# A change to a kernel

A Trainium2 kernel in raw Bass. Each change is traced through the code before it is run; then its result is given, and at the end why.

## The inputs

From the reference program:

~~~python
kernel_name = 'mk_sandwich_d2_jaxref_r8_f50fb9'
~~~

The reference program's inputs, by name, type and shape:

~~~text
L0_attn_hidden_states: float32 [4, 256, 512]
L0_attn_in_proj_w: float32 [512, 2048]
L0_attn_conv_w: float32 [1024, 4]
L0_attn_conv_b: float32 [1024]
L0_attn_x_proj_w: float32 [64, 1024]
L0_attn_dt_proj_w: float32 [1024, 32]
L0_attn_dt_bias: float32 [1024]
L0_attn_A_log: float32 [1024, 16]
L0_attn_D_param: float32 [1024]
L0_attn_out_proj_w: float32 [512, 1024]
L0_attn_dt_ln_w: float32 [32]
L0_attn_B_ln_w: float32 [16]
L0_attn_C_ln_w: float32 [16]
L0_ffn_W_base: float32 [512, 512]
L0_ffn_b_base: float32 [512]
L0_ffn_W_gate: float32 [8, 512]
L0_ffn_W_thr: float32 [512]
L0_ffn_b_thr: float32 [1]
L0_ffn_A_w: float32 [8, 16, 512]
L0_ffn_B_w: float32 [8, 512, 16]
L1_attn_norm_w: float32 [512]
L1_attn_in_proj_w: float32 [18560, 512]
L1_attn_conv_w: float32 [10240, 4]
L1_attn_conv_b: float32 [10240]
L1_attn_dt_bias: float32 [128]
L1_attn_A_log: float32 [128]
L1_attn_Dp: float32 [128]
L1_attn_gnorm_w: float32 [8192]
L1_attn_out_proj_w: float32 [512, 8192]
L1_ffn_w1: float32 [1792, 512]
L1_ffn_w1_scale: float32 [14, 4]
L1_ffn_w3: float32 [1792, 512]
L1_ffn_w3_scale: float32 [14, 4]
L1_ffn_w2: float32 [512, 1792]
L1_ffn_w2_scale: float32 [4, 14]
~~~

## The kernel

This version passes the check below. Parts that the changes do not touch are left out, as marked.

~~~python
from contextlib import ExitStack
import concourse.bass as bass
from concourse import mybir
F32 = mybir.dt.float32
F32R = mybir.dt.float32r
ALU = mybir.AluOpType
ACT = mybir.ActivationFunctionType
AX_X = mybir.AxisListType.X
P = 128
BATCH, SEQ, DM = 4, 256, 512
TOK = BATCH * SEQ
MT = TOK // P
KD = DM // P
HALF = 512
# ... lines 15 to 17 left out
DIN, NST, RNK, TAPS = 1024, 16, 32, 4
# ... lines 19 to 24 left out
NHEAD, HP, NG, NS = 128, 64, 8, 128
# ... lines 26 to 29 left out
INTER, QB, FP8_MAX, Q_EPS = 1792, 128, 448.0, 1e-12
FC = INTER // (2 * QB)
C_ID, C_MASK, C_BLK, C_INV, C_ONE = 0, 128, 384, 448, 449
C_N = 450
class Chain:
    def __init__(self, eng, sem, base=0):
        self.eng, self.sem, self.base, self.n = eng, sem, base, 0
# ... lines 37 to 40 left out
    def wait(self, n=None):
        self.eng.wait_ge(self.sem, self.base + (self.n if n is None else n))
# ... lines 43 to 49 left out
def build(nc, I, out):
    with ExitStack() as top:
        sems = {}
        def sem(name):
            if name not in sems:
                sems[name] = top.enter_context(nc.semaphore(name))
            return sems[name]
# ... lines 57 to 64 left out
        bc_dram = nc.dram_tensor("bc_rows", [2 * NST, TOK], F32, kind="Internal").ap()
# ... lines 66 to 73 left out
        def norm_stage(tag, x, o, load_x, xT, rms, keep, quant=False):
            with scope() as c:
# ... lines 76 to 97 left out
                with nc.Block() as block:
# ... lines 99 to 114 left out
                    def _(dve):
# ... lines 116 to 153 left out
                        if rms:
                            for m in range(MT):
                                dve.tensor_tensor_reduce(sq[:], h[:, m, :], h[:, m, :], 1.0, 0.0, ALU.mult,
# ... lines 157 to 162 left out
                            for m in range(MT):
                                dve.tensor_scalar(h2[:, m, :], h[:, m, :], rs[:, m:m + 1], None,
                                                  ALU.mult).then_inc(s_h, 1)
                            dve.wait_ge(s_x, 16 * ((MT if load_x else 0) + 1))
                        if quant:
                            hq = h[:].rearrange("p m (b k) -> p (m b) k", k=QB)
                            fl = lambda a: a[:].rearrange("p m b -> p (m b)")
                            ch.link(dve.tensor_reduce(fl(qa), hq, AX_X, ALU.max, apply_absolute_value=True))
                            ch.link(dve.tensor_scalar(fl(qs), fl(qa), 1.0 / FP8_MAX, Q_EPS, ALU.mult, ALU.add))
                            ch.link(dve.reciprocal(fl(qr), fl(qs)))
                            for m in range(MT):
                                for b in range(KD):
                                    i = dve.tensor_scalar(h[:, m, b * QB:(b + 1) * QB], h[:, m, b * QB:(b + 1) * QB],
                                                          qr[:, m, b:b + 1], qs[:, m, b:b + 1], ALU.mult, ALU.mult)
                                i.then_inc(s_h, 1)
                        norm_counts["chain"] += ch.n
                        for m in range(MT):
                            dve.wait_ge(s_hi, m0 + m + 1)
                            src = tb[m][:].rearrange("p (k t) -> p k t", k=KD)
                            hi = xT[0][:, :, m * P:(m + 1) * P]
                            lo = xT[1][:, :, m * P:(m + 1) * P]
                            if rms:
                                for k in range(KD):
                                    i = dve.scalar_tensor_tensor(
                                        out=lo[:, k, :], in0=src[:, k, :], scalar=nw[:, k:k + 1],
                                        in1=hi[:, k, :].bitcast(F32), op0=ALU.mult, op1=ALU.subtract)
                            else:
                                i = dve.tensor_tensor(lo, src, hi.bitcast(F32), ALU.subtract)
                            i.then_inc(s_lo, 1)
                    @block.scalar
                    def _(act):
# ... lines 194 to 203 left out
                        for m in range(MT):
                            act.wait_ge(s_t, m0 + m + 1)
                            src = tb[m][:].rearrange("p (k t) -> p k t", k=KD)
                            hi = xT[0][:, :, m * P:(m + 1) * P]
                            if rms:
                                for k in range(KD):
                                    i = act.activation(hi[:, k, :], src[:, k, :], ACT.Copy, scale=nw[:, k:k + 1])
                            else:
                                i = act.activation(hi, src, ACT.Copy)
# ... lines 213 to 232 left out
        with scope() as c0:
            o = sb(c0, "o1", [P, MT, DM])
            with scope() as c1:
                xc = sb(c1, "xc", [P, CD, TOK])
                sz = sb(c1, "sz", [P, CD, TOK])
                with scope() as cdt:
# ... lines 239 to 245 left out
                    scan_params(nc, sem, sb, banks, I, xc, dt, cst, eps, bc_dram)
                    selective_scan(nc, sem, sb, banks, I, xc, dt, ident, bc_dram)
# ... lines 248 to 289 left out
def conv_half(dve, ch, cv, src, w, b):
    c3 = cv.rearrange("p (b t) -> p b t", t=SEQ)
    s3 = src.rearrange("p (b t) -> p b t", t=SEQ)
    ch.link(dve.tensor_scalar(cv, src, w[:, TAPS - 1:TAPS], b, ALU.mult, ALU.add))
    for s in range(1, TAPS):
        i = dve.scalar_tensor_tensor(out=c3[:, :, s:], in0=s3[:, :, :SEQ - s], scalar=w[:, TAPS - 1 - s:TAPS - s],
                                     in1=c3[:, :, s:], op0=ALU.mult, op1=ALU.add)
# ... lines 297 to 301 left out
def scan_in_proj(nc, sem, sb, banks, I, xT, xc, sz):
    with ExitStack() as c:
        ws = [sb(c, f"ip_ws{i}", [P, KD, 2 * P]) for i in range(2)]
# ... lines 305 to 308 left out
        cv = [sb(c, f"ip_cv{i}", [P, HALF]) for i in range(NH)]
# ... lines 310 to 314 left out
        with nc.Block() as block:
            @block.sync
            def _(sp):
                sp.dma_start(cw[:], I["conv_w0"]).then_inc(s_tab, 16)
                sp.dma_start(cb[:], I["conv_b0"]).then_inc(s_tab, 16)
                with sp.Fori(0, CD // 2) as i:
                    for q in range(2):
                        sp.wait_ge(s_lo, i * 2 + (q + 1))
                        sp.dma_start(ws[q][:], rows3(I["w_in0"][bass.ds(i * 2 + q, 1)])).then_inc(s_w[q], 16)
            @block.gpsimd
            def _(pool):
                pool.sem_inc(s_lo, 2)
                with pool.Fori(0, CD // 2) as i:
                    for q in range(2):
# ... lines 329 to 331 left out
                        pool.tensor_scalar(wh[q][:], ws[q][:], 1.0, 0.0, ALU.mult, ALU.add).then_inc(s_hi, 1)
                        pool.wait_ge(s_hi, i * 2 + (q + 1))
                        pool.tensor_tensor(wl[q][:], ws[q][:], wh[q][:].bitcast(F32), ALU.subtract
                                           ).then_inc(s_lo, 1)
            @block.tensor
            def _(pe):
                pe.sem_inc(s_proj, 8)
                with pe.Fori(0, CD // 2) as i:
                    for q in range(2):
                        pe.wait_ge(s_lo, i * 2 + (q + 3))
                        for j in range(4):
                            pe.wait_ge(s_cv if j < 2 else s_sz, i * 4 + (2 * q + j % 2 + 1))
                            n0 = P * (j // 2)
                            t0 = HALF * (j % 2)
                            for k in range(KD):
                                last = mm3(pe, pb[4 * q + j][:],
                                           (wh[q][:, k, n0:n0 + P], wl[q][:, k, n0:n0 + P]),
                                           (xT[0][:, k, t0:t0 + HALF], xT[1][:, k, t0:t0 + HALF]),
                                           k == 0, k == KD - 1)
                            last.then_inc(s_proj, 1)
            @block.vector
            def _(dve):
                dve.sem_inc(s_cv, 4)
                dve.wait_ge(s_tab, 32)
                with dve.Fori(0, CD // 2) as i:
                    ch = Chain(dve, s_ch, i * (4 * links))
                    for q in range(2):
                        for j in range(2):
                            dve.wait_ge(s_proj, i * 8 + (4 * q + j + 9))
                            dve.wait_ge(s_sx, i * 4 + (2 * q + j + 1))
                            conv_half(dve, ch, cv[j][:], pb[4 * q + j][:],
                                      cw[:, bass.ds(i * 2 + q, 1), :].rearrange("p a k -> p (a k)"),
                                      cb[:, bass.ds(i * 2 + q, 1)]).then_inc(s_cv, 1)
            @block.scalar
            def _(act):
                act.sem_inc(s_sx, 2)
                act.sem_inc(s_sz, 4)
                with act.Fori(0, CD // 2) as i:
                    for q in range(2):
                        for j in range(2):
                            act.wait_ge(s_cv, i * 4 + (2 * q + j + 5))
                            act.wait_ge(s_tab, 32)
                            act.activation(xc[:, bass.ds(i * 2 + q, 1), j * HALF:(j + 1) * HALF],
                                           cv[j][:].unsqueeze(1), ACT.Silu).then_inc(s_sx, 1)
                        for j in range(2):
                            act.wait_ge(s_proj, i * 8 + (4 * q + j + 11))
                            act.wait_ge(s_tab, 32)
                            act.activation(sz[:, bass.ds(i * 2 + q, 1), j * HALF:(j + 1) * HALF],
                                           pb[4 * q + 2 + j][:].unsqueeze(1), ACT.Silu).then_inc(s_sz, 1)
def scan_params(nc, sem, sb, banks, I, xc, dt, cst, eps, bc_dram):
    with ExitStack() as c:
        R = RNK + 2 * NST
# ... lines 384 to 396 left out
        s_in, s_pp, s_cp, s_sq, s_ss = sem("sp_in"), sem("sp_proj"), sem("sp_copied"), sem("sp_sq"), sem("sp_sums")
        s_sd, s_rs, s_bcn, s_out = sem("sp_sd"), sem("sp_rs"), sem("sp_normed"), sem("sp_bc_out")
        s_pd, s_act, s_ln, s_dt = sem("sp_dtproj"), sem("sp_act"), sem("sp_ln"), sem("sp_dt")
        with nc.Block() as block:
            @block.sync
            def _(sp):
                for t, n in ((xp, "x_proj"), (dp, "dt_proj"), (db, "dt_bias0"), (lw, "ln_w0")):
                    sp.dma_start(t[:], I[n]).then_inc(s_in, 16)
                sp.wait_ge(s_bcn, 2)
                sp.dma_start(bc_dram, bcn[RNK:R, :]).then_inc(s_out, 16)
                sp.wait_ge(s_out, 16)
            @block.tensor
            def _(pe):
                pe.wait_ge(s_in, 64)
                for h in range(NH):
                    for k in range(CD):
                        i = pe.matmul(pp[h][0:R, :], xp[:, k, :], xc[:, k, h * HALF:(h + 1) * HALF],
                                      start=k == 0, stop=k == CD - 1)
                    i.then_inc(s_pp, 1)
                for h in range(NH):
                    pe.wait_ge(s_sq, h + 1)
                    pe.matmul(pq[h][0:R, :], cst[0:R, C_BLK:C_BLK + R], sq[:, h * HALF:(h + 1) * HALF],
                              start=True, stop=True).then_inc(s_ss, 1)
                pe.wait_ge(s_bcn, 2)
                for k in range(CD):
                    for h in range(NH):
# ... lines 423 to 425 left out
                        pe.matmul(pd[n % 4][:], dp[:, k * P:(k + 1) * P], bcn[0:RNK, h * HALF:(h + 1) * HALF],
                                  start=True, stop=True).then_inc(s_pd, 1)
            @block.vector
            def _(dve):
                for h in range(NH):
                    dve.wait_ge(s_pp, h + 1)
                    dve.tensor_copy(p0[:, h * HALF:(h + 1) * HALF], pp[h][0:R, :]).then_inc(s_cp, 1)
                for h in range(NH):
                    t = slice(h * HALF, (h + 1) * HALF)
# ... lines 435 to 437 left out
                    dve.scalar_tensor_tensor(out=bcn[:, t], in0=p0[:, t], scalar=lw[:, 0:1], in1=rs[:, t],
                                             op0=ALU.mult, op1=ALU.mult).then_inc(s_bcn, 1)
# ... lines 440 to 444 left out
            def _(act):
                for h in range(NH):
                    t = slice(h * HALF, (h + 1) * HALF)
                    act.wait_ge(s_cp, h + 1)
                    act.activation(sq[:, t], p0[:, t], ACT.Square).then_inc(s_sq, 1)
                act.wait_ge(s_in, 64)
                for h in range(NH):
                    t = slice(h * HALF, (h + 1) * HALF)
# ... lines 453 to 455 left out
                for k in range(CD):
                    for h in range(NH):
                        t = slice(h * HALF, (h + 1) * HALF)
# ... lines 459 to 462 left out
                act.wait_ge(s_act, 4 * CD)
                for k in range(CD):
                    act.activation(dt[:, k, :], dt[:, k, :], ACT.Exp, scale=-1.0).then_inc(s_act, 1)
                for k in range(CD):
                    act.wait_ge(s_act, 4 * CD + k + 1)
                    act.activation(dt[:, k, :], dt[:, k, :], ACT.Ln, bias=eps[:, 3:4]).then_inc(s_ln, 1)
def selective_scan(nc, sem, sb, banks, I, xc, dt, ident, bc_dram):
    RA = 4
    with ExitStack() as c:
        bcb = sb(c, "ss_bc", [P, 2 * NST, HALF])
        al = sb(c, "ss_al", [P, CD, NST])
        na = sb(c, "ss_na", [P, CD, NST])
        dd = sb(c, "ss_d", [P, CD])
        dg = sb(c, "ss_dg", [P, P])
        dbx = [sb(c, f"ss_dbx{i}", [P, HALF]) for i in range(2)]
        hh = [sb(c, f"ss_h{i}", [P, HALF]) for i in range(RA)]
        pr = [sb(c, f"ss_pr{i}", [P, HALF]) for i in range(2)]
# ... lines 480 to 490 stand in the diff
            body(CD - 1, True)
        with nc.Block() as block:
            @block.sync
            def _(sp):
# ... lines 495 to 506 stand in the diff
                act.activation(al[:], al[:], ACT.Exp).then_inc(s_a, 1)
                act.wait_ge(s_a, 1)
                act.activation(na[:], al[:], ACT.Copy, scale=-1.0).then_inc(s_a, 1)
                act.wait_ge(s_a, 2)
                act.wait_ge(s_z, RA)
                for half in range(NH):
                    t = slice(half * HALF, (half + 1) * HALF)
                    def decay(k, n):
                        act.wait_ge(s_h, k * NST + (half * UH + n + 1))
                        act.wait_ge(s_a, 2)
                        src = dt[:, bass.ds(k, 1), t].rearrange("p a (b t) -> p (a b) t", t=SEQ)
                        act.activation(da[n % RA][:].rearrange("p (b t) -> p b t", t=SEQ)[:, :, 1:],
                                       src[:, :, 1:], ACT.Exp,
                                       scale=na[:, bass.ds(k, 1), n:n + 1].rearrange("p a n -> p (a n)")
                                       ).then_inc(s_da, 1)
                    def diag(k):
                        act.activation(dg[:], ident, ACT.Copy, scale=dd[:, bass.ds(k, 1)]).then_inc(s_dg, 1)
                    def body(k, last):
                        for n in range(RA, NST):
                            decay(k, n)
                        if not last:
                            for n in range(RA):
                                decay(k + 1, n)
                        act.wait_ge(s_y, (k + half * CD) * (NST + 1) + (2 + NST + 1))
                        act.activation(xc[:, bass.ds(k, 1), t], yb[:].unsqueeze(1), ACT.Copy).then_inc(s_fin, 1)
                        if not last:
                            diag(k + 1)
                    diag(0)
                    for n in range(RA):
                        decay(0, n)
                    tiles(act, body)
                act.wait_ge(s_fin, NH * CD)
            @block.vector
            def _(dve):
                dve.sem_inc(s_h, RA)
                for i in range(RA):
                    dve.memset(da[i][:].rearrange("p (b t) -> p b t", t=SEQ)[:, :, 0:1], 0.0).then_inc(s_z, 1)
                dve.wait_ge(s_in, 32)
                for half in range(NH):
# ... lines 546 to 551 stand in the diff
                        dve.wait_ge(s_dbx, k * NST + half * UH) if half or not isinstance(k, int) else None
                        dve.tensor_tensor(u[:], flat(dt), flat(xc), ALU.mult).then_inc(s_u, 1)
                    def body(k, last):
                        base = k * NST + half * UH
                        for n in range(NST):
                            if n + 1 < NST:
                                inputs(k, n + 1)
                            elif not last:
                                dve.wait_ge(s_u, k + (half * CD + 2))
                                inputs(k + 1, 0)
                            dve.wait_ge(s_dbx, base + (n + 1))
                            dve.wait_ge(s_da, base + (n + 1))
                            dve.wait_ge(s_pr, base + (n + 1))
                            dve.tensor_tensor_scan(hh[n % RA][:], da[n % RA][:], dbx[n % 2][:], 0.0,
                                                   ALU.mult, ALU.add).then_inc(s_h, 1)
                            if n == NST - 2 and not last:
# ... lines 568 to 585 stand in the diff
            @block.tensor
            def _(pe):
                pe.sem_inc(s_y, 2)
                for half in range(NH):
                    t = slice(half * HALF, (half + 1) * HALF)
                    with pe.Fori(0, CD) as k:
                        base = k * NST + half * UH
                        pe.wait_ge(s_dg, k + (half * CD + 1))
                        pe.matmul(yb[:], dg[:], xc[:, bass.ds(k, 1), t].rearrange("p a t -> p (a t)"),
                                  start=True, stop=False).then_inc(s_y, 1)
                        for n in range(NST):
                            pe.wait_ge(s_pr, base + (RA + n + 1))
                            pe.matmul(yb[:], ident, pr[n % 2][:], start=False, stop=n == NST - 1
                                      ).then_inc(s_y, 1)
def scan_out_proj(nc, sem, sb, banks, I, xc, sz, o):
    with ExitStack() as c:
        wo = sb(c, "op_w", [P, CD, DM])
        wh = sb(c, "op_wh", [P, CD, DM], F32R)
# ... lines 604 to 609 left out
        with nc.Block() as block:
# ... lines 611 to 645 left out
            def _(dve):
                def gated(k):
                    dve.tensor_tensor(xc[:, k, :], xc[:, k, :], sz[:, k, :], ALU.mult).then_inc(s_y, 1)
# ... lines 649 to 658 left out
def experts(nc, sem, sb, banks, I, xT, o, ident):
    with ExitStack() as c:
        N2 = NE * ER + GW
        N = DM + N2
        ws = sb(c, "ex_ws", [P, KD, N])
# ... lines 664 to 681 left out
        def last(a):
            return a[:].unsqueeze(2)
        with nc.Block() as block:
            @block.sync
            def _(sp):
                sp.dma_start(ws[:], I["w_ex"]).then_inc(s_w, 16)
                sp.dma_start(bb[:], I["b_base"].partition_broadcast(P).rearrange("p a n -> p (a n)")
                             ).then_inc(s_b, 16)
                sp.dma_start(bt[:], I["b_thr"].partition_broadcast(P).rearrange("p a n -> p (a n)")
# ... lines 691 to 693 left out
            def _(act):
                act.wait_ge(s_w, 16)
                for k in range(KD):
                    act.activation(wh[:, k, :], ws[:, k, :], ACT.Copy).then_inc(s_hi, 1)
# ... lines 698 to 705 left out
            def _(pe):
# ... lines 707 to 715 left out
                def base(m, stop):
# ... lines 717 to 720 left out
                for m in range(4):
                    base(m, False)
# ... lines 723 to 729 left out
                for m in range(MT):
                    if m >= 4:
                        pe.wait_ge(s_o, m - 3)
                        base(m, False)
# ... lines 734 to 737 left out
            def _(dve):
                for k in range(KD):
                    dve.wait_ge(s_hi, k + 1)
                    dve.tensor_tensor(wl[:, k, :], ws[:, k, :], wh[:, k, :].bitcast(F32), ALU.subtract
# ... lines 742 to 750 left out
                dve.tensor_tensor(e[:], g, last(mx).to_broadcast(bc), ALU.subtract).then_inc(s_d, 1)
                dve.wait_ge(s_e, 2)
                ch.link(dve.tensor_reduce(sm[:], e[:], AX_X, ALU.add))
                ch.mark(dve.tensor_scalar(th[:], th[:], MAX_THR, None, ALU.mult))
                ch.link(dve.reciprocal(sm[:], sm[:]))
                ch.link(dve.tensor_tensor(e[:], e[:], last(sm).to_broadcast(bc), ALU.mult))
                ch.link(dve.tensor_tensor(e[:], e[:], last(th).to_broadcast(bc), ALU.subtract))
# ... lines 758 to 762 left out
                ch.link(dve.tensor_tensor(e[:], e[:], last(sm).to_broadcast(bc), ALU.mult))
                for m in range(MT):
                    hv = hg[:, m, 0:NE * ER].rearrange("p (e r) -> p e r", r=ER)
                    ev = e[:, m, :].unsqueeze(2).to_broadcast([P, NE, ER])
                    dve.scalar_tensor_tensor(out=hv, in0=hv, scalar=MOE_SCALE, in1=ev, op0=ALU.mult,
                                             op1=ALU.mult).then_inc(s_hw, 1)
# ... lines 769 to 779 left out
def mixer_steps(nc, sem, sb, banks, I, xT, cst, eps, acs_dram, nacs, dtT):
    ident = cst[:, C_ID:C_ID + P]
    with ExitStack() as c:
        ws = sb(c, "st_ws", [P, KD, P])
# ... lines 784 to 799 left out
        s_in, s_hi, s_lo, s_p, s_act, s_ch, s_go = (sem("st_in"), sem("st_hi"), sem("st_lo"), sem("st_proj"),
# ... lines 801 to 803 left out
        with nc.Block() as block:
            @block.sync
            def _(sp):
                sp.dma_start(ws[:], I["w_dt1"]).then_inc(s_in, 16)
                sp.dma_start(db[:], I["dt_bias1"]).then_inc(s_in, 16)
                sp.dma_start(al[:], I["a_log1"]).then_inc(s_in, 16)
# ... lines 810 to 819 left out
            def _(pe):
                pe.wait_ge(s_lo, 1)
                for h in range(NH):
                    t = slice(h * HALF, (h + 1) * HALF)
# ... lines 824 to 827 left out
                for src, s_ready, dst in ((dt, s_dt, pt), (acs, s_acs, pa)):
                    pe.wait_ge(s_ready, 1)
                    for m in range(MT):
                        i = pe.transpose(dst[m // 4][:, (m % 4) * P:(m % 4 + 1) * P], src[:, m * P:(m + 1) * P], ident)
# ... lines 832 to 834 left out
            def _(act):
                act.wait_ge(s_in, 48)
                act.activation(wh[:], ws[:], ACT.Copy).then_inc(s_hi, 1)
                for h in range(NH):
                    t = slice(h * HALF, (h + 1) * HALF)
# ... lines 840 to 854 left out
            def _(dve):
                dve.wait_ge(s_in, 48)
                dve.wait_ge(s_hi, 1)
                dve.tensor_tensor(wl[:], ws[:], wh[:].bitcast(F32), ALU.subtract).then_inc(s_lo, 1)
# ... lines 859 to 862 left out
                ch.link(dve.tensor_scalar(da[:], dt[:], na[:, 0:1], None, ALU.mult))
                dve.wait_ge(s_go, 2)
                dve.tensor_tensor_scan(acs[:], go[:], da[:], 0.0, ALU.mult, ALU.add).then_inc(s_acs, 1)
# ... lines 866 to 872 left out
def mixer_groups(nc, sem, sb, banks, I, xT, acc, cst, eps, acs_dram, nacs, dtT):
# ... lines 874 to 877 left out
    with ExitStack() as c:
        ws = [sb(c, f"mg_ws{i}", [P, KD, 2 * P]) for i in range(2)]
# ... lines 880 to 887 left out
        cv = [sb(c, f"mg_cv{i}", [P, HALF]) for i in range(NH)]
# ... lines 889 to 908 left out
        py = banks(c, "mg_py", 2)
# ... lines 910 to 920 left out
        CVG = 4 + 2 * PAIRS
# ... lines 922 to 925 left out
        with nc.Block() as block:
            @block.sync
            def _(sp):
                for t, n in ((cwh, "cwh1"), (cbh, "cbh1"), (cwc, "cwc1"), (cbc, "cbc1"), (dp, "d_1"), (gn, "gn_1")):
                    sp.dma_start(t[:], I[n]).then_inc(s_tab, 16)
                def load_w(q, w, n_lo):
                    sp.wait_ge(s_lo, n_lo)
                    sp.dma_start(ws[q][:], rows3(I["w_in1"][bass.ds(w, 1)])).then_inc(s_w[q], 16)
                sp.dma_start(ws[0][:], I["w_in1"][0]).then_inc(s_w[0], 16)
                sp.dma_start(ws[1][:], I["w_in1"][2]).then_inc(s_w[1], 16)
                sp.wait_ge(s_lo, 4)
                sp.dma_start(ws[0][:], I["w_in1"][1]).then_inc(s_w[0], 16)
                with sp.Fori(0, NG) as g:
                    w0 = g * PS + 1
                    for q in range(PAIRS):
                        par = q % 2
                        p = g * PAIRS + q
                        sp.wait_ge(s_seg, p * U + U)
                        sp.dma_start(rows[par][:].bitcast(F32), acs_dram[:, bass.ds(p * 2, 2), :]).then_inc(s_row[par], 16)
                        sp.wait_ge(s_wog, p + 1)
                        sp.dma_start(wos[par][:], I["w_out1"][bass.ds(p, 1)].rearrange("a p n -> (a p) n")
                                     ).then_inc(s_wo[par], 16)
# ... lines 948 to 951 left out
            def _(pool):
                pool.sem_inc(s_lo, 3)
                pool.sem_inc(s_sqt, 1)
                def split(q, w, n_proj, landed):
# ... lines 956 to 958 left out
                    pool.tensor_scalar(wh[q][:], ws[q][:], 1.0, 0.0, ALU.mult, ALU.add).then_inc(s_hi, 1)
                    pool.wait_ge(s_hi, w + 1)
                    pool.tensor_tensor(wl[q][:], ws[q][:], wh[q][:].bitcast(F32), ALU.subtract).then_inc(s_lo, 1)
# ... lines 962 to 964 left out
                with pool.Fori(0, NG) as g:
# ... lines 966 to 969 left out
                    for q in range(PAIRS):
# ... lines 971 to 982 left out
                        pool.tensor_tensor(sq[:], yv, yv, ALU.mult).then_inc(s_sqt, 1)
# ... lines 984 to 987 left out
            def _(pe):
# ... lines 989 to 994 left out
                chunks = [[0, 1, 2], [3], [4], [5], [6], [7], [], []]
                def proj(q, j, ks):
                    t0 = HALF * (j % 2)
                    n0 = P * (j // 2)
                    for k in ks:
                        i = mm3(pe, pb[j][:], (wh[q][:, k, n0:n0 + P], wl[q][:, k, n0:n0 + P]),
                                (xT[0][:, k, t0:t0 + HALF], xT[1][:, k, t0:t0 + HALF]), k == 0, k == KD - 1)
# ... lines 1002 to 1006 left out
                with pe.Fori(0, NG) as g:
# ... lines 1008 to 1020 left out
                    with pe.Fori(0, PAIRS // 2) as qq:
                        for par in range(2):
                            q = qq * 2 + par
# ... lines 1024 to 1041 left out
                            def turn(h):
# ... lines 1043 to 1045 left out
                                for m in range(4):
                                    mt = 4 * h + m
                                    i = pe.transpose(tb[:, m * P:(m + 1) * P], hT[par][:, mt * P:(mt + 1) * P], ident)
                                i.then_inc(s_t, 1)
                            def chunk(n):
# ... lines 1051 to 1058 left out
                                proj(1 - par, j, range(2 * (n % 2), 2 * (n % 2) + 2))
                            for u in range(U):
                                b, hh = u // 2, u % 2
                                if u == 0:
                                    pe.wait_ge(s_row[par], g * 64 + (qq * 16 + 16))
                                    pe.wait_ge(s_cbe, g * 4 + 4)
                                pe.wait_ge(s_e, (p * U + u) * 2 + 2)
                                rv = rows[par][:, hh, b * SEQ:(b + 1) * SEQ]
# ... lines 1067 to 1070 left out
                                for n in chunks[u]:
# ... lines 1072 to 1097 left out
            def _(dve):
# ... lines 1099 to 1109 left out
                def hid_w(w):
                    return cwh[:, bass.ds(w, 1), :].rearrange("p a k -> p (a k)"), cbh[:, bass.ds(w, 1)]
                def c_w(g):
                    return cwc[:, bass.ds(g, 1), :].rearrange("p a k -> p (a k)"), cbc[:, bass.ds(g, 1)]
# ... lines 1114 to 1116 left out
                with dve.Fori(0, NG) as g:
# ... lines 1118 to 1122 left out
                    base = g * (CVG * links) + 4 * links
                    ch = Chain(dve, s_ch, base)
                    for j in range(2):
                        conv(ch, j, (w0 + 3) * 4 + (j + 1), g * CVG + (4 + j + 1), *hid_w(w0))
                    with dve.Fori(0, PAIRS // 2) as qq:
                        for par in range(2):
                            q = qq * 2 + par
                            p = g * PAIRS + q
                            ch = Chain(dve, s_ch, base + (q * (2 * links) + 2 * links))
                            for h in range(2):
# ... lines 1133 to 1135 left out
                                src = tb[:].rearrange("p (m a c) -> p m a c", a=2, c=HP)
                                dtv = dtT[:, 4 * h:4 * h + 4, bass.ds(p * 2, 2)].unsqueeze(3).to_broadcast(
                                    [P, 4, 2, HP])
                                dve.tensor_tensor(dst, src, dtv, ALU.mult).then_inc(s_hc, 1)
                            def out_half(h):
                                t = slice(h * HALF, (h + 1) * HALF)
                                dve.wait_ge(s_y, p * U + (4 * h + 6))
                                dve.scalar_tensor_tensor(out=hT[par][:, t], in0=hT[par][:, t],
                                                         scalar=dp[:, bass.ds(p, 1)], in1=py[h][:], op0=ALU.mult,
# ... lines 1145 to 1148 left out
                                dve.tensor_tensor(yb[:, bass.ds(q, 1), t].rearrange("p a t -> p (a t)"),
                                                  hT[par][:, t], sg[:, t], ALU.mult).then_inc(s_y2, 1)
                            for u in range(U):
                                dve.wait_ge(s_e, (p * U + u) * 2 + 4)
                                dve.wait_ge(s_y, p * U + (u + 1))
                                dve.tensor_tensor(mm[u % 2][:], ee[u % 2][:], cbt[:, u // 2, :], ALU.mult
# ... lines 1155 to 1162 left out
                    ch = Chain(dve, s_ch, base + (2 * PAIRS + 2) * links)
# ... lines 1164 to 1169 left out
                    for m in range(MT):
                        dve.wait_ge(s_out, g * MT + (MT + m + 1))
                        dve.scalar_tensor_tensor(out=acc[:, m, :], in0=obs[m % 4][:], scalar=rs[:, m:m + 1],
                                                 in1=acc[:, m, :], op0=ALU.mult, op1=ALU.add).then_inc(s_acc, 1)
                    dve.wait_ge(s_acc, g * MT + MT)
            @block.scalar
            def _(act):
# ... lines 1177 to 1180 left out
                def silu(n_cv, j, dst):
                    act.wait_ge(s_cv, n_cv)
                    act.activation(dst[:, (j % 2) * HALF:(j % 2 + 1) * HALF], cv[j % 2][:], ACT.Silu
# ... lines 1184 to 1186 left out
                with act.Fori(0, NG) as g:
                    w0 = g * PS + 1
                    act.wait_ge(s_cb, g * 4 + 4)
                    with act.Fori(0, PAIRS // 2) as qq:
                        for par in range(2):
                            q = qq * 2 + par
                            p = g * PAIRS + q
                            for j in range(2):
                                act.wait_ge(s_y2, p * 2 + 1)
                                silu(g * CVG + (q * 2 + (5 + j)), j, hT[par])
                            for j in range(2, 4):
                                act.wait_ge(s_proj, (w0 + q + 3) * 4 + (j + 1))
                                act.wait_ge(s_y2, p * 2 + 3)
                                act.activation(sg[:, (j - 2) * HALF:(j - 1) * HALF], pb[j][:], ACT.Silu
                                               ).then_inc(s_gt, 1)
                            for u in range(U):
# ... lines 1203 to 1207 left out
                                for a, jc in ((slice(0, 3, 2), 0), (slice(1, 2), 1)):
                                    act.activation(e3[:, a, :], g3[:, a, :], ACT.Exp,
                                                   bias=nacs[:, 2 * b + jc, bass.ds(p * 2 + hh, 1)]
                                                   ).then_inc(s_e, 1)
                                if u == 3:
                                    act.wait_ge(s_wo[par], g * 64 + (qq * 16 + 16))
                                    act.wait_ge(s_out, g * MT + MT)
                                    act.wait_ge(s_tab, 96)
                                    act.activation(wog[:, bass.ds(q, 1), :], wos[par][:].unsqueeze(1), ACT.Copy,
                                                   scale=gn[:, bass.ds(p, 1)]).then_inc(s_wog, 1)
# ... lines 1218 to 1222 left out
def ffn(nc, sem, sb, banks, I, xT, o, ident):
    with ExitStack() as c:
        CW = 2 * QB
        ws = sb(c, "ff_ws", [P, 2, KD, CW])
        w2s = sb(c, "ff_w2s", [P, 2, DM])
# ... lines 1228 to 1231 left out
        sc = sb(c, "ff_sc", [P, 2, FC, KD, 2])
        sc2 = sb(c, "ff_sc2", [P, FC, 2, KD])
# ... lines 1234 to 1243 left out
        s_sc, s_w, s_dq, s_hi, s_lo = sem("ff_sc_in"), sem("ff_w_in"), sem("ff_dequant"), sem("ff_hi"), sem("ff_lo")
# ... lines 1245 to 1249 left out
        def chunks(eng, body):
            with eng.Fori(0, FC // 2) as i:
                for par in range(2):
                    body(i * 2 + par, par)
            body(FC - 1, 0)
        with nc.Block() as block:
            @block.sync
            def _(sp):
                sp.dma_start(sc[:], I["w13_scale"].partition_broadcast(P).rearrange(
                    "p a (s f k b) -> p (a s) f k b", s=2, f=FC, k=KD)).then_inc(s_sc, 16)
                sp.dma_start(sc2[:], I["w2_scale"].partition_broadcast(P).rearrange(
                    "p a (f b n) -> p (a f) b n", f=FC, b=2)).then_inc(s_sc, 16)
                def body(f, par):
                    sp.wait_ge(s_lo, f * 2 + 2)
                    sp.dma_start(ws[:], I["w13"][bass.ds(f, 1)].rearrange("a p s k n -> (a p) s k n")
                                 ).then_inc(s_w, 16)
                    sp.dma_start(w2s[:], I["w2"][bass.ds(f, 1)].rearrange("a p b n -> (a p) b n")).then_inc(s_w, 16)
                chunks(sp, body)
            @block.gpsimd
            def _(pool):
                pool.sem_inc(s_lo, 2)
                def body(f, par):
                    pool.wait_ge(s_dq, f * 3 + 3)
                    pool.wait_ge(s_o, f * MT + 1)
                    fl = lambda a: a[:].rearrange("p a k n -> p (a k n)")
                    f2 = lambda a: a[:].rearrange("p a n -> p (a n)")
                    pool.sem_inc(s_gate, 1)
                    pool.tensor_scalar(fl(wh[par]), fl(ws), 1.0, 0.0, ALU.mult, ALU.add).then_inc(s_hi, 1)
                    pool.tensor_scalar(f2(w2h[par]), f2(w2s), 1.0, 0.0, ALU.mult, ALU.add).then_inc(s_hi, 1)
                    pool.wait_ge(s_hi, f * 2 + 2)
                    pool.tensor_tensor(fl(wl[par]), fl(ws), fl(wh[par]).bitcast(F32), ALU.subtract).then_inc(s_lo, 1)
                    pool.tensor_tensor(f2(w2l[par]), f2(w2s), f2(w2h[par]).bitcast(F32), ALU.subtract
                                       ).then_inc(s_lo, 1)
                chunks(pool, body)
            @block.tensor
            def _(pe):
                pe.sem_inc(s_o, MT + 1)
                def body(f, par):
                    base = f * MT
                    def turn(m):
                        pe.wait_ge(s_h, base + (m + 1))
                        pe.wait_ge(s_hl, base + (m + 1))
                        for b in range(2):
                            i = pe.transpose(pt[m % 2][:, b * QB:(b + 1) * QB], h[m % 2][:, b * QB:(b + 1) * QB],
                                             ident)
                        i.then_inc(s_t, 1)
                    def down(m):
                        pe.wait_ge(s_hl, base + (m + 3))
                        pe.wait_ge(s_acc, base + (m + 1))
                        for b in range(2):
                            r = slice(b * QB, (b + 1) * QB)
                            i = mm3(pe, po[m % 2][:], (hh[m % 2][:, r], hl[m % 2][:, r]),
                                    (w2h[par][:, b, :], w2l[par][:, b, :]), b == 0, b == 1)
                        i.then_inc(s_o, 1)
                    pe.wait_ge(s_lo, f * 2 + 4)
                    for m in range(MT):
                        pe.wait_ge(s_h0, base + (m + 1))
                        t = slice(m * P, (m + 1) * P)
                        for s in range(2):
                            for k in range(KD):
                                i = mm3(pe, pg[m % 2][:, s * CW:(s + 1) * CW], (xT[0][:, k, t], xT[1][:, k, t]),
                                        (wh[par][:, s, k, :], wl[par][:, s, k, :]), k == 0, k == KD - 1)
                        i.then_inc(s_gu, 1)
                        if m >= 1:
                            turn(m - 1)
                        if m >= 2:
                            down(m - 2)
                    turn(MT - 1)
                    down(MT - 2)
                    down(MT - 1)
                chunks(pe, body)
            @block.scalar
            def _(act):
                def body(f, par):
                    base = f * MT
                    def hi(m):
                        act.wait_ge(s_t, base + (m + 1))
                        act.wait_ge(s_o, base + (m + MT))
                        act.activation(hh[m % 2][:], pt[m % 2][:, 0:CW], ACT.Copy).then_inc(s_hh, 1)
                    for m in range(MT):
                        act.wait_ge(s_gu, base + (m + 1))
                        act.wait_ge(s_h0, base + (m + 1))
                        act.activation(g[m % 2][:], pg[m % 2][:, 0:CW], ACT.Silu).then_inc(s_g, 1)
                        if m >= 1:
                            hi(m - 1)
                    hi(MT - 1)
                chunks(act, body)
            @block.vector
            def _(dve):
                dve.sem_inc(s_h0, 2)
                dve.sem_inc(s_hl, 2)
                dve.sem_inc(s_acc, 2)
# ... lines 1342 to 1359 stand in the diff
                        dve.tensor_tensor(hl[m % 2][:], pt[m % 2][:, 0:CW], hh[m % 2][:].bitcast(F32), ALU.subtract
                                          ).then_inc(s_hl, 1)
                    def add(m):
                        dve.wait_ge(s_o, base + (m + MT + 2))
                        dve.tensor_tensor(o[:, m, :], o[:, m, :], po[m % 2][:], ALU.add).then_inc(s_acc, 1)
                    for m in range(MT):
                        i = m % 2
                        dve.wait_ge(s_g, base + (m + 1))
                        dve.wait_ge(s_t, base + m) if m else None
                        hv = h[i][:].rearrange("p (b n) -> p b n", n=QB)
                        dve.tensor_tensor(h[i][:], g[i][:], pg[i][:, CW:2 * CW], ALU.mult).then_inc(s_h0, 1)
                        dve.wait_ge(s_h0, base + (m + 3))
                        ch.link(dve.tensor_reduce(qa[i][:], hv, AX_X, ALU.max, apply_absolute_value=True))
                        ch.link(dve.tensor_scalar(qs[i][:], qa[i][:], 1.0 / FP8_MAX, Q_EPS, ALU.mult, ALU.add))
                        ch.link(dve.reciprocal(qr[i][:], qs[i][:]))
                        ch.link(dve.tensor_tensor(hv, hv, qr[i][:].unsqueeze(2).to_broadcast([P, 2, QB]), ALU.mult))
                        dve.tensor_tensor(hv, hv, qs[i][:].unsqueeze(2).to_broadcast([P, 2, QB]), ALU.mult
                                          ).then_inc(s_h, 1)
                        if m >= 1:
# ... lines 1379 to 1388 stand in the diff
    f = lambda n: np.asarray(a[n])
    z = lambda *s: np.zeros(s, np.float32)
    def ktile(w, n):
        return w.reshape(-1, n, KD, P).transpose(0, 3, 2, 1)
    def col(v, n):
        return v.reshape(n, P).T
    consts = z(P, C_N)
    consts[:, C_ID:C_ID + P] = np.eye(P)
    tri = np.where(np.arange(P)[:, None] > np.arange(P)[None, :], -1e30, 0.0)
    consts[:, C_MASK:C_MASK + P] = tri
    consts[:, C_MASK + P:C_MASK + 2 * P] = tri
    edges = (0, RNK, RNK + NST, RNK + 2 * NST)
    for lo, hi in zip(edges, edges[1:]):
        consts[lo:hi, C_BLK + lo:C_BLK + hi] = 1.0
        consts[lo:hi, C_INV] = 1.0 / (hi - lo)
    consts[:, C_ONE] = 1.0
    w0 = f("L0_attn_in_proj_w").T
    w0 = np.concatenate([w0[:DIN].reshape(CD, P, DM), w0[DIN:].reshape(CD, P, DM)], 1)
# ... lines 1407 to 1430 left out
    def chunks(w):
        return w.reshape(FC, 2 * QB, KD, P).transpose(0, 3, 2, 1)
    def scales(s):
        return s.reshape(FC, 2, KD).transpose(0, 2, 1)
    return {
# ... lines 1436 to 1444 left out
        "a_log0": f("L0_attn_A_log").reshape(CD, P, NST).transpose(1, 0, 2),
# ... lines 1446 to 1461 left out
        "w13": np.stack([chunks(f("L1_ffn_w1")), chunks(f("L1_ffn_w3"))], 2),
        "w13_scale": np.stack([scales(f("L1_ffn_w1_scale")), scales(f("L1_ffn_w3_scale"))]).reshape(1, -1),
        "w2": f("L1_ffn_w2").T.reshape(FC, 2, P, DM).transpose(0, 2, 1, 3),
# ... lines 1465 to 1480 left out
~~~

## The check

Each version is built for the chip and then run in the instruction-level simulator with its race detector on. The run must end, and the outputs must be finite and agree with the reference within bounds. A version can fail by a data race, a semaphore race, a deadlock, NaN or inf, wrong values, a read of memory that it has not written, or a refusal by the build. The simulator fills memory that was never written with NaN and refuses most reads of bytes that still belong to an earlier tile. The race detector takes semaphore waits and drains, with what follows from them, as order. Queue order serves between TensorE's matmuls and transposes, except in the row-tile case below; on another engine it does not order a compute instruction's write after an earlier compute instruction's read, whatever the distance. It also counts as data races, when nothing orders them, two engines on one PSUM bank and 32-partition quadrant, reads included; two matmuls from different row tiles of one tiling mode into one bank and quadrant; and two Pool instructions in which different Q7 cores both read or both write the same 16 partitions, the cores being counted from each operand's start partition. A wait on an engine's compute instruction covers its earlier compute instructions. Most reads of SBUF or PSUM bytes last written under another tensor's name are refused, padding included.

## Change 1, to the kernel above

~~~diff
--- before.py
+++ after.py
@@ -480,11 +480,16 @@
         da = banks(c, "ss_da", RA)
         u, = banks(c, "ss_u", 1)
         yb, = banks(c, "ss_y", 1)
-        s_in, s_bc = sem("ss_in"), sem("ss_bc_in")
+        s_in = sem("ss_in")
+        s_bc = [sem(f"ss_bc_in{i}") for i in range(NST // 4)]
         s_a, s_z, s_da, s_u, s_dbx, s_h = (sem("ss_a"), sem("ss_zero"), sem("ss_decay"), sem("ss_u_ready"),
                                            sem("ss_dbx_ready"), sem("ss_h_ready"))
         s_pr, s_y, s_dg, s_fin = sem("ss_prod"), sem("ss_summed"), sem("ss_diag"), sem("ss_done")
         UH = CD * NST
+        BR = 4
+        def rows_landed(eng, half, n):
+            if n % BR == 0:
+                eng.wait_ge(s_bc[n // BR], 32 * (half + 1))
         def tiles(eng, body):
             with eng.Fori(0, CD - 1) as k:
                 body(k, False)
@@ -495,12 +500,14 @@
                 sp.dma_start(al[:], I["a_log0"]).then_inc(s_in, 16)
                 sp.dma_start(dd[:], I["d_0"]).then_inc(s_in, 16)
                 for half in range(NH):
-                    if half:
-                        sp.wait_ge(s_dbx, UH)
-                        sp.wait_ge(s_pr, RA + UH)
-                    for r in range(0, 2 * NST, 8):
-                        src = bc_dram[r:r + 8, half * HALF:(half + 1) * HALF]
-                        sp.dma_start(bcb[:, r:r + 8, :], src.partition_broadcast(P)).then_inc(s_bc, 16)
+                    for r0 in range(0, NST, BR):
+                        if half:
+                            sp.wait_ge(s_dbx, UH - NST + r0 + BR)
+                        for r in (r0, NST + r0):
+                            if half and r >= NST:
+                                sp.wait_ge(s_pr, RA + UH - NST + r0 + BR)
+                            src = bc_dram[r:r + BR, half * HALF:(half + 1) * HALF]
+                            sp.dma_start(bcb[:, r:r + BR, :], src.partition_broadcast(P)).then_inc(s_bc[r0 // BR], 16)
             @block.scalar
             def _(act):
                 act.wait_ge(s_in, 32)
@@ -546,6 +553,7 @@
                     t = slice(half * HALF, (half + 1) * HALF)
                     def inputs(k, n):
                         dve.wait_ge(s_h, (k * NST) + (half * UH + n + RA - 1))
+                        rows_landed(dve, half, n)
                         dve.tensor_tensor(dbx[n % 2][:], u[:], bcb[:, n, :], ALU.mult).then_inc(s_dbx, 1)
                     def dt_x(k):
                         flat = lambda a: a[:, bass.ds(k, 1), t].rearrange("p a t -> p (a t)")
@@ -568,18 +576,17 @@
                                 dt_x(k + 1)
                     dt_x(0)
                     dve.wait_ge(s_u, half * CD + 1)
-                    dve.wait_ge(s_bc, 64 * (half + 1))
                     inputs(0, 0)
                     tiles(dve, body)
             @block.gpsimd
             def _(pool):
                 pool.sem_inc(s_pr, RA)
                 for half in range(NH):
-                    pool.wait_ge(s_bc, 64 * (half + 1))
                     with pool.Fori(0, CD) as k:
                         base = k * NST + half * UH
                         for n in range(NST):
                             pool.wait_ge(s_h, base + (RA + n + 1))
+                            rows_landed(pool, half, n)
                             pool.wait_ge(s_y, k * (NST + 1) + (half * CD * (NST + 1) + n + (1 if n < 2 else 2)))
                             pool.tensor_tensor(pr[n % 2][:], hh[n % RA][:], bcb[:, NST + n, :], ALU.mult
                                                ).then_inc(s_pr, 1)
@@ -1342,18 +1349,20 @@
                 dve.memset(o[:], 0.0).then_inc(s_z, 1)
                 dve.wait_ge(s_sc, 32)
                 dve.wait_ge(s_z, 1)
-                def body(f, par):
-                    base = f * MT
+                def dequantise(f, part):
                     dve.wait_ge(s_w, f * 32 + 32)
-                    for s in range(2):
-                        wv = ws[:, s].rearrange("p k (b n) -> p (k b) n", n=QB)
-                        scv = sc[:, s, bass.ds(f, 1)].rearrange("p a k b -> p (a k b)")
-                        dve.tensor_tensor(wv, wv, scv.unsqueeze(2).to_broadcast([P, 2 * KD, QB]), ALU.mult
-                                          ).then_inc(s_dq, 1)
-                    wv = w2s[:].rearrange("p b (o n) -> p (b o) n", n=QB)
-                    scv = sc2[:, bass.ds(f, 1)].rearrange("p a b o -> p (a b o)")
+                    if part < 2:
+                        wv = ws[:, part].rearrange("p k (b n) -> p (k b) n", n=QB)
+                        scv = sc[:, part, bass.ds(f, 1)].rearrange("p a k b -> p (a k b)")
+                    else:
+                        wv = w2s[:].rearrange("p b (o n) -> p (b o) n", n=QB)
+                        scv = sc2[:, bass.ds(f, 1)].rearrange("p a b o -> p (a b o)")
                     dve.tensor_tensor(wv, wv, scv.unsqueeze(2).to_broadcast([P, 2 * KD, QB]), ALU.mult
                                       ).then_inc(s_dq, 1)
+                for part in range(3):
+                    dequantise(0, part)
+                def body(f, par, last=False):
+                    base = f * MT
                     ch = Chain(dve, s_ch, f * (MT * LINKS))
                     def lo(m):
                         dve.wait_ge(s_hh, base + (m + 1))
@@ -1379,10 +1388,15 @@
                             lo(m - 1)
                         if m >= 2:
                             add(m - 2)
+                        if 1 <= m <= 3 and not last:
+                            dequantise(f + 1, m - 1)
                     lo(MT - 1)
                     add(MT - 2)
                     add(MT - 1)
-                chunks(dve, body)
+                with dve.Fori(0, FC // 2) as i:
+                    for par in range(2):
+                        body(i * 2 + par, par)
+                body(FC - 1, 0, True)
                 dve.wait_ge(s_acc, FC * MT + 2)
 def laid_out(a):
     import numpy as np
~~~

### Trace

1. Hunks in order.
- Scan setup: `s_bc` becomes four semaphores `ss_bc_in0..3`; `BR = 4`; new helper `rows_landed`.
- Scan SP: loads of `bcb` go in 4-row pieces, rows r0 and NST+r0 both incrementing `s_bc[r0 // BR]`; half 1 waits per piece on `s_dbx` and `s_pr`.
- Scan DVE `inputs` and the Pool loop: per-piece waits added, the two `64 * (half + 1)` waits removed.
- FFN DVE: dequantising of `ws`/`w2s` leaves the start of `body(f)`; `dequantise(0, 0..2)` runs first, and `dequantise(f + 1, m - 1)` runs at m = 1, 2, 3 except in the last body. `chunks(dve, body)` is written out.

2. Constants: DIN is 1024 and P 128. The half-0 totals fit CD = 8, so `UH = CD * NST` = 128. NST//4 = 4 semaphores and r0 = 0, 4, 8, 12. Pieces are rows 0-3 with 16-19, and so on to 12-15 with 28-31: all 32 rows of `bcb` once, none out of bounds. A piece has the shape [128, 4, 512] on both sides. Three more semaphores are needed against the 256 on the core, of which some are reserved; the total of names is not fully printed.

3. Half 0 arrival. Each piece has two DMAs of 16, so `s_bc[j]` reaches 32 only when both are complete. DVE `inputs(0, 0)` waits `s_bc[0] >= 32`, then reads row 0; n = 1, 2, 3 follow in its program behind that wait; n = 4 waits on `s_bc[1]`. Pool reads `bcb[:, NST + n, :]` behind the same kind of wait. Row 16+n belongs to `s_bc[n // 4]`, since `for r in (r0, NST + r0)` puts both on that index. Can 32 be met by a partial set? The Trainium skill's DMA page says that two DMAs sharing a semaphore can mix their partial increments, so that only the whole sum tells that data landed. Here the wait is for the whole sum of the only two in flight, so each is complete.

4. Half 1 overwrite. For r0 = 0, SP waits `s_dbx >= 128 - 16 + 0 + 4` = 116. `s_dbx` gets one increment per `inputs`; the multiply for (k = 7, n = 3) is number 112 + 4 = 116. So the last half-0 reads of rows 0-3 are complete. For rows 16-19 SP waits `s_pr >= 4 + 128 - 16 + 4` = 120. Pool starts `s_pr` at 4, and its product for (7, 3) makes 4 + 112 + 4 = 120. For r0 = 12 the values are 128 and 132, the half totals. No reader is overtaken, including the run-ahead `inputs(k + 1, 0)`, which is counted under k + 1 in the same sequence.

5. Half 1 reads. `rows_landed(…, 1, n)` waits for 64, four full DMAs. Can the wait for 32 or 64 be met by differing increments? A half-1 DMA on `s_bc[0]` is issued only after `s_dbx` 116, which lies behind DVE's passed wait for 32, so the first 32 is always the half-0 pair. 64 needs all four. Pool repeats its wait for 32 at k = 7, n = 0 and may do so while the half-1 load of rows 0-3 adds to the semaphore, as DVE can be up to four scans ahead (`s_pr, base + (n + 1)`). The value is already at least 32 then, from increments Pool itself waited for at k = 0, and it only rises. The wait's outcome and the data it protects, rows 16-19 of half 0, do not depend on the new increment, since their overwrite waits on `s_pr` 120. No meeting by an alternative set exists.

6. Deadlock in the scan? DVE at half 1 `inputs(0, 0)` waits on `s_bc[0] >= 64`. That needs SP past `s_dbx` 116 and `s_pr` 120. DVE has issued all half-0 work by then, and Pool's product (7, 3) needs `s_h` from that work and `s_y` from PE, whose half-0 matmuls need `s_pr` and `s_dg` of half 0 only. ACT's half-0 decays precede its half-1 ones. SP's later pieces also wait only on half-0 counts. No cycle.

7. FFN counts. FC = 1792 / 256 = 7: the loop bodies have f = 0..5 and the tail has f = 6 with `last`. Parts 0-2 of 0 come from the prologue, and parts of 1..6 come from bodies 0..5; the index `bass.ds(f + 1, 1)` reaches at most 6 of 7. `s_dq` gets three increments per f, in order, so Pool's `f * 3 + 3` still holds. At f = 6 nothing is dequantised beyond the end.

8. Does the early dequantise touch `ws` still in use? It waits `s_w >= (f + 1) * 32 + 32`, both loads of f + 1. SP issues those after `s_lo >= (f + 1) * 2 + 2`; with the initial 2 this means both Pool subtractions of f are complete. For f = 0: 4 = 2 + 2. So Pool's reads of `ws` and `w2s` are behind. Pool in turn reads f + 1 only after `s_dq`, 6 for f + 1 = 1.

9. Does the early split overwrite weights in use? Pool for f + 1 writes `wh[1 - par]` once `s_o >= (f + 1) * 8 + 1`. `s_o` starts at 9, so for f + 1 = 2 it needs 17, which is 9 + 8: all eight `down` of chunk 0, the former user of slot 0. The last of those is the last PE instruction of that chunk, and the TensorE page says matmuls complete in program order, so the gate matmuls are covered too. Chunk f itself uses the other slot.

10. Deadlock in the FFN? DVE at m = 1 of body f blocks on `s_w` for f + 1. It came there after `s_g` of m = 1, so PE had passed `s_lo >= f * 2 + 4`: Pool's split of f is finished and SP can load with no help from DVE. Pool's split of f + 1 waits for chunk f - 1's downs; DVE's last `add` of f - 1 had already waited for the last of them. At worst PE idles for part of the load. No cycle.

11. DVE neighbours of the added multiplies: `lo`, `add` and the chain use `hl`, `o`, `h`, `qa..qr`, not `ws`, `w2s`, `sc` or `sc2`. The chain's `s_ch` base is untouched since `dequantise` does not call `link`. `s_sc >= 32` precedes the prologue. The operands are SBUF with matching [128, 8, 128] broadcasts, the same forms as before, so no PSUM bank is added.

12. Forecast: no fault follows. The riskiest access is SP's half-1 refill of `bcb` while Pool may still read half-0 rows; `sp.wait_ge(s_pr, RA + UH - NST + r0 + BR)` closes it. A small remaining risk is a strict detector view of Pool's repeated wait in step 5. The version should pass.

Verdict before the run: it passes the check (chance of passing: 86 in 100).

### Result

The version passed the check.

## Why change 1 passed

A near version failed with a semaphore race:

~~~text
SemaphoreRace: DVE (I-1428) waits for semaphore $135 ss_bc_in >= 16, which can be met by SP (I-869) (incremented it to 16) and also by SP (I-876) (incremented it to 128): on hardware the wait may pass after either.
~~~

From that version to this one:

~~~diff
--- before.py
+++ after.py
@@ -481,5 +481,6 @@
         u, = banks(c, "ss_u", 1)
         yb, = banks(c, "ss_y", 1)
-        s_in, s_bc = sem("ss_in"), sem("ss_bc_in")
+        s_in = sem("ss_in")
+        s_bc = [sem(f"ss_bc_in{i}") for i in range(NST // 4)]
         s_a, s_z, s_da, s_u, s_dbx, s_h = (sem("ss_a"), sem("ss_zero"), sem("ss_decay"), sem("ss_u_ready"),
                                            sem("ss_dbx_ready"), sem("ss_h_ready"))
@@ -487,7 +488,7 @@
         UH = CD * NST
         BR = 4
-        def rows_landed(eng, half, n, is_c):
+        def rows_landed(eng, half, n):
             if n % BR == 0:
-                eng.wait_ge(s_bc, 32 * (half * NST // BR + n // BR) + (32 if is_c else 16))
+                eng.wait_ge(s_bc[n // BR], 32 * (half + 1))
         def tiles(eng, body):
             with eng.Fori(0, CD - 1) as k:
@@ -507,5 +508,5 @@
                                 sp.wait_ge(s_pr, RA + UH - NST + r0 + BR)
                             src = bc_dram[r:r + BR, half * HALF:(half + 1) * HALF]
-                            sp.dma_start(bcb[:, r:r + BR, :], src.partition_broadcast(P)).then_inc(s_bc, 16)
+                            sp.dma_start(bcb[:, r:r + BR, :], src.partition_broadcast(P)).then_inc(s_bc[r0 // BR], 16)
             @block.scalar
             def _(act):
@@ -553,5 +554,5 @@
                     def inputs(k, n):
                         dve.wait_ge(s_h, (k * NST) + (half * UH + n + RA - 1))
-                        rows_landed(dve, half, n, False)
+                        rows_landed(dve, half, n)
                         dve.tensor_tensor(dbx[n % 2][:], u[:], bcb[:, n, :], ALU.mult).then_inc(s_dbx, 1)
                     def dt_x(k):
@@ -586,5 +587,5 @@
                         for n in range(NST):
                             pool.wait_ge(s_h, base + (RA + n + 1))
-                            rows_landed(pool, half, n, True)
+                            rows_landed(pool, half, n)
                             pool.wait_ge(s_y, k * (NST + 1) + (half * CD * (NST + 1) + n + (1 if n < 2 else 2)))
                             pool.tensor_tensor(pr[n % 2][:], hh[n % RA][:], bcb[:, NST + n, :], ALU.mult
~~~

The easiest place to break was the arrival of the `bcb` pieces. Up to eight loads are in flight in a half, and each consumer waits for a part of them. The near version counted all of them on one `s_bc`, with thresholds such as `32 * (half * NST // BR + n // BR) + 16`. Its first DVE threshold was 16. The message says `ss_bc_in >= 16` can be met by SP I-869, which incremented it to 16, and also by SP I-876, which incremented it to 128. Those are likely the first and the last of half 0's eight loads (8 × 16 = 128).

The rule comes from the message and from the Trainium skill's page on DMA: engines finish independently, so with several DMAs in flight together on one semaphore a partial count does not say whose data landed.

Here `.then_inc(s_bc[r0 // BR], 16)` puts exactly two loads on each semaphore in a half, and `eng.wait_ge(s_bc[n // BR], 32 * (half + 1))` asks for their full sum. The half-1 pair cannot join early: SP first waits for `UH - NST + r0 + BR` on `s_dbx`, 116 for the first piece, and DVE reaches that count only after its own wait for 32.

The trace in hindsight. The forecast was right. Steps 3 and 5 decided it: 32 is the sum of the only two loads in flight on that semaphore, and 64 needs all four. Steps 4 and 9 recount correctly: 116, 120, 128, 132, and 17 = 9 + 8.

Step 10 also holds: the value in `s_lo >= f * 2 + 4` is reached only after DVE's dequantise of f, but DVE has that behind it when it blocks, and SP's wait for f + 1, `(f + 1) * 2 + 2`, is the same count, so the load needs nothing more from DVE.

Step 5's doubt over Pool's repeated wait for 32 while half-1 loads add to the semaphore is settled for the checker: the run raised no race there. On a chip the value is already at least 32, so that wait is harmless; not run.

To carry over. When a bulk load is split into pieces that consumers await separately, check that each wait asks for the full sum of every DMA on its semaphore that is ordered neither after the wait nor after the completion of the DMAs it counts; a prefix count over loads in flight together on one shared semaphore does not identify a piece.
